# A change to a kernel

A Trainium2 kernel in Tile for eight cores. Each change is traced through the code before it is run; then its result is given, and at the end why.

## The kernel

This version passes the check below.

~~~python
import numpy as np
import ml_dtypes
import concourse.bass as bass
import concourse.tile as tile
from concourse import mybir
F32 = mybir.dt.float32
F16 = mybir.dt.float16
BF = mybir.dt.bfloat16
U32 = mybir.dt.uint32
ACT = mybir.ActivationFunctionType
ALU = mybir.AluOpType
AX = mybir.AxisListType
NCORE = 8
N = 256
C = 128
H = 16
HD = 8
E = 8
F = 352
NCH = E * F // 128
def input_shard_spec():
    return {"L0_attn_x": (("core_a", "core_b", "hbm"), None, None)}
def _const_bf16():
    ident = np.eye(128, dtype=np.float32)
    sel = np.zeros((4, 128, 128), np.float32)
    selr = np.zeros((4, 128, 128), np.float32)
    for g in range(4):
        for j in range(4):
            for d in range(HD):
                h = 4 * g + j
                sel[g, h * HD + d, 32 * j + d] = 1.0
                if d < 4:
                    selr[g, h * HD + d + 4, 32 * j + d] = -1.0
                else:
                    selr[g, h * HD + d - 4, 32 * j + d] = 1.0
    j_ = np.arange(128)[:, None]
    n_ = np.arange(128)[None, :]
    d_qk = np.minimum(n_ - j_, 0).astype(np.float32)
    d_kq = np.minimum(j_ - n_, 0).astype(np.float32)
    aug_s = np.zeros((128, 2, N), np.float32)
    aug_c = np.zeros((128, 2, N), np.float32)
    pos = np.arange(N)
    late = (pos >= 128).astype(np.float32)
    early = 1.0 - late
    for j in range(4):
        aug_s[32 * j + 8, 0] = late
        aug_c[32 * j + 8, 1] = pos * early
        aug_c[32 * j + 9, 0] = -pos * late
        aug_s[32 * j + 9, 1] = early
        aug_c[32 * j + 10, 1] = -1.0
    esel = np.zeros((128, 128), np.float32)
    for p in range(128):
        esel[p // 16, p] = 1.0
    parts = [ident] + list(sel) + list(selr) + [d_qk, d_kq, aug_s.reshape(128, 512), aug_c.reshape(128, 512), esel]
    return np.concatenate(parts, axis=1).astype(ml_dtypes.bfloat16)
def _const_trig():
    inv = 1.0 / 10000.0 ** (np.arange(0, HD, 2, dtype=np.float32) / HD)
    fr = np.arange(N, dtype=np.float32)[:, None] * inv[None, :]
    cos = np.cos(fr).T
    sin = np.sin(fr).T
    rows = np.arange(128) % 4
    sc = HD ** -0.5
    t = np.stack([cos[rows] * sc, cos[rows], sin[rows] * sc, sin[rows]], axis=1)
    return np.ascontiguousarray(t.reshape(128, 4 * N)).astype(np.float32)
def kernel(tc, ins, outs):
    nc = tc.nc
    out = outs[0]
    x_in = ins["L0_attn_x"]
    cb_np = _const_bf16()
    cb_d = nc.inline_tensor(cb_np, name="cb_tab")
    trig_d = nc.inline_tensor(_const_trig(), name="trig_tab")
    with tc.sbuf_pool(name="w", bufs=1) as wp, tc.sbuf_pool(name="s", bufs=2) as sp, \
         tc.psum_pool(name="pu", bufs=2) as pu, tc.psum_pool(name="pv", bufs=2) as pv, \
         tc.psum_pool(name="py", bufs=1) as py:
        xb = wp.tile([128, 2, C], BF, name="xb")
        nc.sync.dma_start(out=xb[:], in_=x_in[0].rearrange("(i p) d -> p i d", p=128))
        cb = wp.tile([128, cb_np.shape[1]], BF, name="cb")
        nc.scalar.dma_start(out=cb[:], in_=cb_d[:, :])
        w1 = wp.tile([128, E * F], BF, name="w1")
        v1 = wp.tile([128, E * F], BF, name="v1")
        w2 = wp.tile([128, NCH, C], BF, name="w2")
        rw = wp.tile([128, E], BF, name="rw")
        nc.gpsimd.dma_start(out=rw[:], in_=ins["L0_ffn_router_w"][:, :])
        nc.sync.dma_start(out=w1[:].rearrange("d (e f) -> d e f", e=E), in_=ins["L0_ffn_w1"].rearrange("e d f -> d e f"))
        nc.sync.dma_start(out=v1[:].rearrange("d (e f) -> d e f", e=E), in_=ins["L0_ffn_v1"].rearrange("e d f -> d e f"))
        nc.sync.dma_start(out=w2[:], in_=ins["L0_ffn_w2"].rearrange("e f d -> (e f) d").rearrange("(p c) d -> p c d", c=NCH))
        qw = wp.tile([128, 3, C], BF, name="qw")
        nc.scalar.dma_start(out=qw[:], in_=ins["L0_attn_qkv_w"].rearrange("(t p) c -> p t c", p=128))
        pw = wp.tile([128, C], BF, name="pw")
        nc.scalar.dma_start(out=pw[:], in_=ins["L0_attn_proj_w"][:, :])
        rows = wp.tile([1, 2, C], BF, name="rows")
        nc.gpsimd.dma_start(out=rows[:, 0, :], in_=ins["L0_ffn_bias"][None, :])
        nc.gpsimd.dma_start(out=rows[:, 1, :], in_=ins["L0_attn_proj_b"][None, :])
        slp = wp.tile([128, H], BF, name="slp")
        nc.gpsimd.dma_start(out=slp[:], in_=ins["L0_attn_slopes"][None, :].broadcast_to([128, H]))
        slg = wp.tile([128, 4], BF, name="slg")
        for j in range(4):
            nc.gpsimd.dma_start(
                out=slg[32 * j:32 * j + 32, :],
                in_=ins["L0_attn_slopes"].rearrange("(g j) -> j g", j=4)[j:j + 1, :].broadcast_to([32, 4]),
                allow_slow_non_contiguous=True)
        trig = wp.tile([128, 4 * N], F32, name="trig")
        nc.sync.dma_start(out=trig[:], in_=trig_d[:, :])
        o = 0
        ident = cb[:, 0:128]
        sel = [cb[:, 128 + 128 * g:256 + 128 * g] for g in range(4)]
        selr = [cb[:, 640 + 128 * g:768 + 128 * g] for g in range(4)]
        d_qk = cb[:, 1152:1280]
        d_kq = cb[:, 1280:1408]
        aug_s = cb[:, 1408:1920]
        aug_c = cb[:, 1920:2432]
        esel_b = cb[0:8, 2432:2560]
        id16 = wp.tile([128, 128], F16, name="id16")
        nc.vector.tensor_copy(out=id16[:], in_=ident)
        esel = wp.tile([8, 128], F16, name="esel")
        nc.vector.tensor_copy(out=esel[:], in_=esel_b)
        mhalf = wp.tile([128, 2], F32, name="mhalf")
        nc.gpsimd.memset(mhalf[:], -0.5)
        econst = wp.tile([128, 2 * E], F32, name="econst")
        nc.gpsimd.memset(econst[:], float(np.e))
        ones = wp.tile([1, 128], BF, name="ones")
        nc.gpsimd.memset(ones[:], 1.0)
        iot = wp.tile([128, 2, E], F32, name="iot")
        nc.gpsimd.iota(iot[:], pattern=[[0, 2], [1, E]], base=0, channel_multiplier=0, allow_small_or_imprecise_dtypes=True)
        hb = wp.tile([1, C], BF, name="hb")
        nc.scalar.mul(out=hb[:], in_=rows[:, 0, :], mul=0.5)
        xf = wp.tile([128, 2, C], F32, name="xf")
        nc.vector.tensor_copy(out=xf[:], in_=xb[:])
        sl8 = wp.tile([128, H], F32, name="sl8")
        nc.gpsimd.tensor_scalar(out=sl8[:], in0=slp[:], scalar1=8.0, scalar2=None, op0=ALU.mult)
        sg8 = wp.tile([128, 4], F32, name="sg8")
        nc.gpsimd.tensor_scalar(out=sg8[:], in0=slg[:], scalar1=8.0, scalar2=None, op0=ALU.mult)
        sI = wp.tile([128, H, 128], BF, name="sI")
        augs = [wp.tile([128, 512], BF, name=f"aug{g}") for g in range(4)]
        def attn_consts():
            for h in range(H):
                nc.gpsimd.tensor_scalar(out=sI[:, h, :], in0=ident, scalar1=sl8[:, h:h + 1], scalar2=None, op0=ALU.mult)
            for g in range(4):
                nc.vector.scalar_tensor_tensor(out=augs[g][:], in0=aug_s, scalar=sg8[:, g:g + 1], in1=aug_c, op0=ALU.mult, op1=ALU.add)
        wT = wp.tile([128, 4, 128], BF, name="wT")
        def weight_transposes():
            ps = pv.tile([128, 4, 128], BF, tag="v", name="wt_ps")
            for t in range(3):
                nc.tensor.transpose(out=ps[:, t, :], in_=qw[:, t, :], identity=ident)
            nc.tensor.transpose(out=ps[:, 3, :], in_=pw[:], identity=ident)
            nc.vector.tensor_copy(out=wT[:], in_=ps[:])
        def layernorm_T(xt, dst):
            st = sp.tile([128, 2, 6], F32, tag="st", name="st")
            mv = sp.tile([128, 2, 2], F32, tag="mv", name="mv")
            rstd = sp.tile([128, 2], F32, tag="rstd", name="rstd")
            xn = sp.tile([128, 2, C], F16, tag="xn", name="xn")
            for i in range(2):
                nc.vector.bn_stats(out=st[:, i, :], in_=xt[:, i, :])
                nc.vector.bn_aggr(out=mv[:, i, :], in_=st[:, i, :])
            ve = sp.tile([128, 2], F32, tag="ve", name="ve")
            nc.vector.tensor_scalar(out=ve[:], in0=mv[:, :, 1], scalar1=1e-5, scalar2=None, op0=ALU.add)
            nc.gpsimd.tensor_tensor(out=rstd[:], in0=ve[:], in1=mhalf[:], op=ALU.pow)
            ps = pv.tile([128, 2, 128], F16, tag="v", name="lnT")
            for i in range(2):
                nc.vector.tensor_scalar(out=xn[:, i, :], in0=xt[:, i, :], scalar1=mv[:, i, 0:1], scalar2=rstd[:, i:i + 1],
                                        op0=ALU.subtract, op1=ALU.mult)
                nc.tensor.transpose(out=ps[:, i, :], in_=xn[:, i, :], identity=id16[:])
            nc.vector.tensor_copy(out=dst[:].rearrange("p (i t) -> p i t", i=2), in_=ps[:])
        def router(xnT, G):
            lg_ps = pv.tile([128, 2, E], F32, tag="v", name="lg_ps")
            for i in range(2):
                nc.tensor.matmul(out=lg_ps[:, i, :], lhsT=xnT[:, i * 128:(i + 1) * 128], rhs=rw[:], start=(i == 0), stop=(i == 1),
                                 skip_group_check=True)
            lg = sp.tile([128, 2, E], F32, tag="lg", name="lg")
            nc.vector.tensor_copy(out=lg[:], in_=lg_ps[:])
            mx = sp.tile([128, 2, 8], F32, tag="mx", name="mx")
            ix = sp.tile([128, 2, 8], U32, tag="ix", name="ix")
            for i in range(2):
                nc.vector.max(out=mx[:, i, :], in_=lg[:, i, :])
                nc.vector.max_index(out=ix[:, i, :], in_max=mx[:, i, :], in_values=lg[:, i, :])
            z = sp.tile([128, 2, E], F32, tag="z", name="z")
            nc.vector.tensor_tensor(out=z[:], in0=lg[:], in1=mx[:, :, 0:1].broadcast_to([128, 2, E]), op=ALU.subtract)
            ez = sp.tile([128, 2, E], F32, tag="ez", name="ez")
            nc.gpsimd.tensor_tensor(out=ez[:].rearrange("p a b -> p (a b)"), in0=econst[:], in1=z[:].rearrange("p a b -> p (a b)"), op=ALU.pow)
            sm = sp.tile([128, 2], F32, tag="sm", name="sm")
            nc.vector.tensor_reduce(out=sm[:], in_=ez[:], axis=AX.X, op=ALU.add)
            rs = sp.tile([128, 2], F32, tag="rs", name="rs")
            nc.vector.reciprocal(out=rs[:], in_=sm[:])
            ixf = sp.tile([128, 2, 2], F32, tag="ixf", name="ixf")
            nc.vector.tensor_copy(out=ixf[:], in_=ix[:, :, 0:2])
            mk = sp.tile([128, 2, E], F32, tag="mk", name="mk")
            mk2 = sp.tile([128, 2, E], F32, tag="mk2", name="mk2")
            nc.vector.tensor_tensor(out=mk[:], in0=iot[:], in1=ixf[:, :, 0:1].broadcast_to([128, 2, E]), op=ALU.is_equal)
            nc.vector.tensor_tensor(out=mk2[:], in0=iot[:], in1=ixf[:, :, 1:2].broadcast_to([128, 2, E]), op=ALU.is_equal)
            nc.vector.tensor_tensor(out=mk[:], in0=mk[:], in1=mk2[:], op=ALU.add)
            ga = sp.tile([128, 2, E], F32, tag="ga", name="ga")
            nc.vector.tensor_tensor(out=ga[:], in0=ez[:], in1=rs[:].rearrange("p (a o) -> p a o", o=1).broadcast_to([128, 2, E]), op=ALU.mult)
            gt = sp.tile([128, 2, E], F16, tag="gt", name="gt")
            nc.vector.scalar_tensor_tensor(out=gt[:], in0=ga[:], scalar=0.5, in1=mk[:], op0=ALU.mult, op1=ALU.mult)
            gT_ps = pv.tile([8, 2, 128], F16, tag="v", name="gT_ps")
            for i in range(2):
                nc.tensor.transpose(out=gT_ps[:, i, :], in_=gt[:, i, :], identity=id16[:])
            gT = sp.tile([8, 2, 128], F16, tag="gT", name="gT")
            nc.vector.tensor_copy(out=gT[:], in_=gT_ps[:])
            G_ps = pv.tile([128, N], F32, tag="v", name="G_ps")
            nc.tensor.matmul(out=G_ps[:], lhsT=esel[:], rhs=gT[:].rearrange("e i t -> e (i t)"), start=True, stop=True)
            nc.vector.tensor_copy(out=G[:], in_=G_ps[:])
        def ffn(xt, dst):
            xnT = sp.tile([128, N], F16, tag="xnT", name="xnT")
            layernorm_T(xt, xnT)
            G = sp.tile([128, N], BF, tag="G", name="G")
            y = [py.tile([128, 512], F32, tag=f"y{i}", name=f"y{i}") for i in range(2)]
            for i in range(2):
                nc.tensor.matmul(out=y[i][:, 0:C], lhsT=ones[:], rhs=hb[:], start=True, stop=False)
            router(xnT, G)
            blocks = [(b, min(4, NCH - b)) for b in range(0, NCH, 4)]
            hs = []
            for c0, n in blocks:
                u = pu.tile([128, 4, N], F32, tag="u", name="u")
                for k in range(n):
                    nc.tensor.matmul(out=u[:, k, :], lhsT=w1[:, c0 + k::NCH], rhs=xnT[:], start=(k % 2 == 0), stop=True, skip_group_check=True)
                g = sp.tile([128, 4, N], BF, tag="g", name="g", bufs=3)
                nc.scalar.activation(out=g[:, 0:n, :], in_=u[:, 0:n, :], func=ACT.Gelu)
                t = sp.tile([128, 4, N], BF, tag="t", name="t", bufs=3)
                h = sp.tile([128, 4, N], BF, tag="h", name="h", bufs=3)
                for k0 in range(0, n, 2):
                    v = pv.tile([128, 2, N], F32, tag="v", name="v")
                    for k in range(2):
                        nc.tensor.matmul(out=v[:, k, :], lhsT=v1[:, c0 + k0 + k::NCH], rhs=xnT[:], start=(k == 0), stop=True, skip_group_check=True)
                    nc.vector.tensor_tensor(out=t[:, k0:k0 + 2, :], in0=v[:], in1=g[:, k0:k0 + 2, :], op=ALU.mult)
                    eng = nc.gpsimd if k0 == 0 else nc.vector
                    eng.tensor_tensor(out=h[:, k0:k0 + 2, :], in0=t[:, k0:k0 + 2, :],
                                      in1=G[:].rearrange("p (o t) -> p o t", o=1).broadcast_to([128, 2, N]), op=ALU.mult)
                for k in range(n):
                    for i in range(2):
                        nc.tensor.matmul(out=y[i][:, 0:C], lhsT=h[:, k, i * 128:(i + 1) * 128], rhs=w2[:, c0 + k, :],
                                         start=False, stop=(c0 + k == NCH - 1))
            for i in range(2):
                nc.vector.tensor_tensor(out=dst[:, i, :], in0=y[i][:, 0:C], in1=xt[:, i, :], op=ALU.add)
        def attention(xt, dst):
            xnT = sp.tile([128, N], F16, tag="xnT", name="xnT")
            layernorm_T(xt, xnT)
            qk_ps = pv.tile([128, 2, N], F32, tag="v", name="qk_ps")
            for t in range(2):
                nc.tensor.matmul(out=qk_ps[:, t, :], lhsT=wT[:, t, :], rhs=xnT[:], start=(t == 0), stop=True, skip_group_check=True)
            A = sp.tile([128, 512], BF, tag="A", name="A")
            B = sp.tile([128, 512], BF, tag="B", name="B")
            qkf = qk_ps[:].rearrange("p a b -> p (a b)")
            nc.vector.tensor_tensor(out=A[:], in0=qkf, in1=trig[:, 0:512], op=ALU.mult)
            nc.vector.tensor_tensor(out=B[:], in0=qkf, in1=trig[:, 512:1024], op=ALU.mult)
            v_ps = pv.tile([128, 2, C], F32, tag="v", name="v_ps")
            for i in range(2):
                nc.tensor.matmul(out=v_ps[:, i, :], lhsT=xnT[:, i * 128:(i + 1) * 128], rhs=wT[:, 2, :], start=(i == 0), stop=True, skip_group_check=True)
            V = sp.tile([128, 2, H, HD + 1], BF, tag="V", name="V")
            nc.gpsimd.memset(V[:, :, :, HD:HD + 1], 1.0)
            nc.scalar.copy(out=V[:, :, :, 0:HD], in_=v_ps[:].rearrange("p i (h d) -> p i h d", d=HD))
            O_ps = py.tile([128, 2, H, HD + 1], F32, tag="y0", name="O_ps")
            first = [True]
            for g in range(4):
                qk_g_ps = pv.tile([128, 512], F32, tag="v", name="qk_g_ps")
                nc.tensor.matmul(out=qk_g_ps[:], lhsT=sel[g], rhs=A[:], start=True, stop=False)
                nc.tensor.matmul(out=qk_g_ps[:], lhsT=selr[g], rhs=B[:], start=False, stop=True)
                qk = sp.tile([128, 512], BF, tag="qk", name="qk")
                nc.vector.tensor_tensor(out=qk[:], in0=qk_g_ps[:], in1=augs[g][:], op=ALU.add)
                M = sp.tile([128, 2, 128], BF, tag="M", name="M")
                nc.gpsimd.memset(M[:], 0.0)
                Mv = M[:].rearrange("p i (j r) -> p j i r", r=32)
                S = [pu.tile([128, 2, 2, 256], F32, tag="u", name="S") for _ in range(2)]
                for i in range(2):
                    for j in range(4):
                        nc.tensor.matmul(out=S[j // 2][:, j % 2, i, :], lhsT=qk[32 * j:32 * j + 32, i * 128:(i + 1) * 128],
                                         rhs=qk[32 * j:32 * j + 32, 256:512], start=(i == 0), stop=False, skip_group_check=True)
                for j in range(4):
                    for i in range(2):
                        nc.tensor.matmul(out=S[j // 2][:, j % 2, i, i * 128:(i + 1) * 128], lhsT=sI[:, 4 * g + j, :], rhs=d_qk,
                                         start=False, stop=True, skip_group_check=True)
                for jj in range(2):
                    nc.vector.tensor_reduce(out=Mv[:, 2 * jj:2 * jj + 2, :, 10], in_=S[jj][:], axis=AX.X, op=ALU.max)
                Mt = pv.tile([128, 2, 128], BF, tag="v", name="Mt")
                for i in range(2):
                    nc.tensor.transpose(out=Mt[:, i, :], in_=M[:, i, :], identity=ident)
                q2 = sp.tile([128, N], BF, tag="q2", name="q2")
                nc.vector.tensor_tensor(out=q2[:], in0=Mt[:].rearrange("p i t -> p (i t)"), in1=qk[:, 0:256], op=ALU.add)
                T = [pu.tile([128, 2, 2, 256], F32, tag="u", name="T") for _ in range(2)]
                for i in range(2):
                    for j in range(4):
                        nc.tensor.matmul(out=T[j // 2][:, j % 2, i, :], lhsT=qk[32 * j:32 * j + 32, 256 + i * 128:256 + (i + 1) * 128],
                                         rhs=q2[32 * j:32 * j + 32, :], start=(i == 0), stop=False, skip_group_check=True)
                for j in range(4):
                    for i in range(2):
                        nc.tensor.matmul(out=T[j // 2][:, j % 2, i, i * 128:(i + 1) * 128], lhsT=sI[:, 4 * g + j, :], rhs=d_kq,
                                         start=False, stop=True, skip_group_check=True)
                P = sp.tile([128, 4, 2, 256], BF, tag="P", name="P")
                for jj in range(2):
                    nc.scalar.activation(out=P[:, 2 * jj:2 * jj + 2, :, :], in_=T[jj][:], func=ACT.Exp)
                for j in range(4):
                    h = 4 * g + j
                    for i in range(2):
                        for kt in range(2):
                            nc.tensor.matmul(out=O_ps[:, i, h, :], lhsT=P[:, j, kt, i * 128:(i + 1) * 128], rhs=V[:, kt, h, :],
                                             start=first[0], stop=(kt == 1), skip_group_check=True)
                            first[0] = False
            rec = sp.tile([128, 2, H, 1], F32, tag="rec", name="rec")
            nc.vector.reciprocal(out=rec[:], in_=O_ps[:, :, :, HD:HD + 1])
            On = sp.tile([128, 2, C], BF, tag="On", name="On")
            nc.vector.tensor_tensor(out=On[:].rearrange("p i (h d) -> p i h d", d=HD), in0=O_ps[:, :, :, 0:HD],
                                    in1=rec[:].broadcast_to([128, 2, H, HD]), op=ALU.mult)
            OT_ps = pv.tile([128, 2, 128], BF, tag="v", name="OT_ps")
            for i in range(2):
                nc.tensor.transpose(out=OT_ps[:, i, :], in_=On[:, i, :], identity=ident)
            OT = sp.tile([128, 2, 128], BF, tag="OT", name="OT")
            nc.vector.tensor_copy(out=OT[:], in_=OT_ps[:])
            pr = py.tile([128, 2, C], F32, tag="y1", name="pr")
            for i in range(2):
                nc.tensor.matmul(out=pr[:, i, :], lhsT=OT[:, i, :], rhs=wT[:, 3, :], start=(i == 0), stop=False, skip_group_check=True)
                nc.tensor.matmul(out=pr[:, i, :], lhsT=ones[:], rhs=rows[:, 1, :], start=False, stop=True, skip_group_check=True)
            nc.vector.tensor_tensor(out=dst[:], in0=pr[:], in1=xt[:], op=ALU.add)
        x1 = wp.tile([128, 2, C], F32, name="x1")
        x2 = wp.tile([128, 2, C], F32, name="x2")
        mine = wp.tile([128, 2, C], BF, name="mine")
        every = wp.tile([128, NCORE, 2, C], BF, name="every")
        ffn(xf, x1)
        attn_consts()
        weight_transposes()
        attention(x1, x2)
        ffn(x2, mine)
        with tc.collective(replica_groups=[list(range(NCORE))], shared_outs=[every[:]], sems=1) as cc:
            (recv,) = cc.sems
            cc.remote_dma_broadcast_einops(every[:].rearrange("p r i d -> p r (i d)"), mine[:].rearrange("p i d -> p (i d)"),
                                           remote_sem=recv, repeat="R p f -> S p R f")
            cc.wait_inc(recv, 16, acquire=[every[:]])
        nc.sync.dma_start(out=out.rearrange("r (i p) d -> p r i d", p=128), in_=every[:])
~~~

## The check

Each version is built for the chip and then run in the instruction-level simulator with its race detector on. The run must end, and the outputs must be finite and agree with the reference within bounds. A version can fail by a data race, a semaphore race, a deadlock, NaN or inf, wrong values, a read of memory that it has not written, or a refusal by the build. The simulator fills memory that was never written with NaN and refuses most reads of bytes that still belong to an earlier tile. Tile gives a tile its slot at its first write; tiles of one tag take their slots in the order in which the code first writes them, while other ready work may be reordered; a deadlock over slots is found when the kernel is built.

## Change 1, to the kernel above

~~~diff
--- before.py
+++ after.py
@@ -68,26 +68,31 @@
     x_in = ins["L0_attn_x"]
     cb_np = _const_bf16()
     cb_d = nc.inline_tensor(cb_np, name="cb_tab")
+    c16_np = np.zeros((128, 256), np.float16)
+    c16_np[:, 0:128] = np.eye(128)
+    for p in range(128):
+        c16_np[p // 16, 128 + p] = 1.0
+    c16_d = nc.inline_tensor(c16_np, name="c16_tab")
     trig_d = nc.inline_tensor(_const_trig(), name="trig_tab")
     with tc.sbuf_pool(name="w", bufs=1) as wp, tc.sbuf_pool(name="s", bufs=2) as sp, \
          tc.psum_pool(name="pu", bufs=2) as pu, tc.psum_pool(name="pv", bufs=2) as pv, \
          tc.psum_pool(name="py", bufs=1) as py:
         xb = wp.tile([128, 2, C], BF, name="xb")
         nc.sync.dma_start(out=xb[:], in_=x_in[0].rearrange("(i p) d -> p i d", p=128))
-        cb = wp.tile([128, cb_np.shape[1]], BF, name="cb")
-        nc.scalar.dma_start(out=cb[:], in_=cb_d[:, :])
+        c16 = wp.tile([128, 256], F16, name="c16")
+        nc.scalar.dma_start(out=c16[:], in_=c16_d[:, :])
         w1 = wp.tile([128, E * F], BF, name="w1")
         v1 = wp.tile([128, E * F], BF, name="v1")
         w2 = wp.tile([128, NCH, C], BF, name="w2")
         rw = wp.tile([128, E], BF, name="rw")
-        nc.gpsimd.dma_start(out=rw[:], in_=ins["L0_ffn_router_w"][:, :])
         nc.sync.dma_start(out=w1[:].rearrange("d (e f) -> d e f", e=E), in_=ins["L0_ffn_w1"].rearrange("e d f -> d e f"))
+        nc.scalar.dma_start(out=rw[:], in_=ins["L0_ffn_router_w"][:, :])
         nc.sync.dma_start(out=v1[:].rearrange("d (e f) -> d e f", e=E), in_=ins["L0_ffn_v1"].rearrange("e d f -> d e f"))
         nc.sync.dma_start(out=w2[:], in_=ins["L0_ffn_w2"].rearrange("e f d -> (e f) d").rearrange("(p c) d -> p c d", c=NCH))
         qw = wp.tile([128, 3, C], BF, name="qw")
-        nc.scalar.dma_start(out=qw[:], in_=ins["L0_attn_qkv_w"].rearrange("(t p) c -> p t c", p=128))
+        nc.sync.dma_start(out=qw[:], in_=ins["L0_attn_qkv_w"].rearrange("(t p) c -> p t c", p=128))
         pw = wp.tile([128, C], BF, name="pw")
-        nc.scalar.dma_start(out=pw[:], in_=ins["L0_attn_proj_w"][:, :])
+        nc.sync.dma_start(out=pw[:], in_=ins["L0_attn_proj_w"][:, :])
         rows = wp.tile([1, 2, C], BF, name="rows")
         nc.gpsimd.dma_start(out=rows[:, 0, :], in_=ins["L0_ffn_bias"][None, :])
         nc.gpsimd.dma_start(out=rows[:, 1, :], in_=ins["L0_attn_proj_b"][None, :])
@@ -99,9 +104,10 @@
                 out=slg[32 * j:32 * j + 32, :],
                 in_=ins["L0_attn_slopes"].rearrange("(g j) -> j g", j=4)[j:j + 1, :].broadcast_to([32, 4]),
                 allow_slow_non_contiguous=True)
+        cb = wp.tile([128, cb_np.shape[1]], BF, name="cb")
+        nc.sync.dma_start(out=cb[:], in_=cb_d[:, :])
         trig = wp.tile([128, 4 * N], F32, name="trig")
         nc.sync.dma_start(out=trig[:], in_=trig_d[:, :])
-        o = 0
         ident = cb[:, 0:128]
         sel = [cb[:, 128 + 128 * g:256 + 128 * g] for g in range(4)]
         selr = [cb[:, 640 + 128 * g:768 + 128 * g] for g in range(4)]
@@ -109,23 +115,23 @@
         d_kq = cb[:, 1280:1408]
         aug_s = cb[:, 1408:1920]
         aug_c = cb[:, 1920:2432]
-        esel_b = cb[0:8, 2432:2560]
-        id16 = wp.tile([128, 128], F16, name="id16")
-        nc.vector.tensor_copy(out=id16[:], in_=ident)
-        esel = wp.tile([8, 128], F16, name="esel")
-        nc.vector.tensor_copy(out=esel[:], in_=esel_b)
-        mhalf = wp.tile([128, 2], F32, name="mhalf")
-        nc.gpsimd.memset(mhalf[:], -0.5)
-        econst = wp.tile([128, 2 * E], F32, name="econst")
-        nc.gpsimd.memset(econst[:], float(np.e))
+        id16 = c16[:, 0:128]
+        esel = c16[0:8, 128:256]
+        nc.scalar.preload_act_table_set("natural_log_exp_and_others")
+        junk = wp.tile([128, 512], BF, name="junk")
+        nc.vector.memset(junk[:], 0.0)
         ones = wp.tile([1, 128], BF, name="ones")
-        nc.gpsimd.memset(ones[:], 1.0)
+        nc.vector.memset(ones[:], 1.0)
+        epsc = wp.tile([128, 1], F32, name="epsc")
+        nc.vector.memset(epsc[:], 1e-5)
         iot = wp.tile([128, 2, E], F32, name="iot")
         nc.gpsimd.iota(iot[:], pattern=[[0, 2], [1, E]], base=0, channel_multiplier=0, allow_small_or_imprecise_dtypes=True)
         hb = wp.tile([1, C], BF, name="hb")
-        nc.scalar.mul(out=hb[:], in_=rows[:, 0, :], mul=0.5)
-        xf = wp.tile([128, 2, C], F32, name="xf")
-        nc.vector.tensor_copy(out=xf[:], in_=xb[:])
+        nc.gpsimd.tensor_scalar(out=hb[:], in0=rows[:, 0, :], scalar1=0.5, scalar2=None, op0=ALU.mult)
+        def warm(k, n=512):
+            wt = pv.tile([128, 512], F32, tag="v", name="warm")
+            for _ in range(k):
+                nc.tensor.matmul(out=wt[:, 0:n], lhsT=junk[:, 0:128], rhs=junk[:, 0:n], start=True, stop=True)
         sl8 = wp.tile([128, H], F32, name="sl8")
         nc.gpsimd.tensor_scalar(out=sl8[:], in0=slp[:], scalar1=8.0, scalar2=None, op0=ALU.mult)
         sg8 = wp.tile([128, 4], F32, name="sg8")
@@ -152,16 +158,16 @@
             for i in range(2):
                 nc.vector.bn_stats(out=st[:, i, :], in_=xt[:, i, :])
                 nc.vector.bn_aggr(out=mv[:, i, :], in_=st[:, i, :])
-            ve = sp.tile([128, 2], F32, tag="ve", name="ve")
-            nc.vector.tensor_scalar(out=ve[:], in0=mv[:, :, 1], scalar1=1e-5, scalar2=None, op0=ALU.add)
-            nc.gpsimd.tensor_tensor(out=rstd[:], in0=ve[:], in1=mhalf[:], op=ALU.pow)
+            lnv = sp.tile([128, 2], F32, tag="lnv", name="lnv")
+            nc.scalar.activation(out=lnv[:], in_=mv[:, :, 1], func=ACT.Ln, bias=epsc[:])
+            nc.scalar.activation(out=rstd[:], in_=lnv[:], func=ACT.Exp, scale=-0.5)
             ps = pv.tile([128, 2, 128], F16, tag="v", name="lnT")
             for i in range(2):
                 nc.vector.tensor_scalar(out=xn[:, i, :], in0=xt[:, i, :], scalar1=mv[:, i, 0:1], scalar2=rstd[:, i:i + 1],
                                         op0=ALU.subtract, op1=ALU.mult)
-                nc.tensor.transpose(out=ps[:, i, :], in_=xn[:, i, :], identity=id16[:])
+                nc.tensor.transpose(out=ps[:, i, :], in_=xn[:, i, :], identity=id16)
             nc.vector.tensor_copy(out=dst[:].rearrange("p (i t) -> p i t", i=2), in_=ps[:])
-        def router(xnT, G):
+        def router(xnT):
             lg_ps = pv.tile([128, 2, E], F32, tag="v", name="lg_ps")
             for i in range(2):
                 nc.tensor.matmul(out=lg_ps[:, i, :], lhsT=xnT[:, i * 128:(i + 1) * 128], rhs=rw[:], start=(i == 0), stop=(i == 1),
@@ -175,8 +181,14 @@
                 nc.vector.max_index(out=ix[:, i, :], in_max=mx[:, i, :], in_values=lg[:, i, :])
             z = sp.tile([128, 2, E], F32, tag="z", name="z")
             nc.vector.tensor_tensor(out=z[:], in0=lg[:], in1=mx[:, :, 0:1].broadcast_to([128, 2, E]), op=ALU.subtract)
+            th = sp.tile([128, 2, E], F32, tag="th", name="th")
+            nc.scalar.activation(out=th[:], in_=z[:], func=ACT.Tanh, scale=0.5)
+            den = sp.tile([128, 2, E], F32, tag="den", name="den")
+            nc.vector.tensor_scalar(out=den[:], in0=th[:], scalar1=-1.0, scalar2=1.0, op0=ALU.mult, op1=ALU.add)
+            rden = sp.tile([128, 2, E], F32, tag="rden", name="rden")
+            nc.vector.reciprocal(out=rden[:], in_=den[:])
             ez = sp.tile([128, 2, E], F32, tag="ez", name="ez")
-            nc.gpsimd.tensor_tensor(out=ez[:].rearrange("p a b -> p (a b)"), in0=econst[:], in1=z[:].rearrange("p a b -> p (a b)"), op=ALU.pow)
+            nc.vector.scalar_tensor_tensor(out=ez[:], in0=th[:], scalar=1.0, in1=rden[:], op0=ALU.add, op1=ALU.mult)
             sm = sp.tile([128, 2], F32, tag="sm", name="sm")
             nc.vector.tensor_reduce(out=sm[:], in_=ez[:], axis=AX.X, op=ALU.add)
             rs = sp.tile([128, 2], F32, tag="rs", name="rs")
@@ -192,44 +204,96 @@
             nc.vector.tensor_tensor(out=ga[:], in0=ez[:], in1=rs[:].rearrange("p (a o) -> p a o", o=1).broadcast_to([128, 2, E]), op=ALU.mult)
             gt = sp.tile([128, 2, E], F16, tag="gt", name="gt")
             nc.vector.scalar_tensor_tensor(out=gt[:], in0=ga[:], scalar=0.5, in1=mk[:], op0=ALU.mult, op1=ALU.mult)
+            return gt
+        def gate_bcast(gt, G):
             gT_ps = pv.tile([8, 2, 128], F16, tag="v", name="gT_ps")
             for i in range(2):
-                nc.tensor.transpose(out=gT_ps[:, i, :], in_=gt[:, i, :], identity=id16[:])
+                nc.tensor.transpose(out=gT_ps[:, i, :], in_=gt[:, i, :], identity=id16)
             gT = sp.tile([8, 2, 128], F16, tag="gT", name="gT")
             nc.vector.tensor_copy(out=gT[:], in_=gT_ps[:])
             G_ps = pv.tile([128, N], F32, tag="v", name="G_ps")
-            nc.tensor.matmul(out=G_ps[:], lhsT=esel[:], rhs=gT[:].rearrange("e i t -> e (i t)"), start=True, stop=True)
+            nc.tensor.matmul(out=G_ps[:], lhsT=esel, rhs=gT[:].rearrange("e i t -> e (i t)"), start=True, stop=True)
             nc.vector.tensor_copy(out=G[:], in_=G_ps[:])
         def ffn(xt, dst):
             xnT = sp.tile([128, N], F16, tag="xnT", name="xnT")
             layernorm_T(xt, xnT)
+            nc.scalar.preload_act_table_set("gelu_and_others")
             G = sp.tile([128, N], BF, tag="G", name="G")
-            y = [py.tile([128, 512], F32, tag=f"y{i}", name=f"y{i}") for i in range(2)]
-            for i in range(2):
-                nc.tensor.matmul(out=y[i][:, 0:C], lhsT=ones[:], rhs=hb[:], start=True, stop=False)
-            router(xnT, G)
+            Gb = G[:].rearrange("p (o t) -> p o t", o=1).broadcast_to([128, 2, N])
+            gt = router(xnT)
             blocks = [(b, min(4, NCH - b)) for b in range(0, NCH, 4)]
-            hs = []
-            for c0, n in blocks:
+            nb = len(blocks)
+            y = [None, None]
+            gs = [None] * nb
+            hs = [None] * nb
+            ts = [None] * nb
+            def u_stage(s):
+                c0, n = blocks[s]
                 u = pu.tile([128, 4, N], F32, tag="u", name="u")
                 for k in range(n):
                     nc.tensor.matmul(out=u[:, k, :], lhsT=w1[:, c0 + k::NCH], rhs=xnT[:], start=(k % 2 == 0), stop=True, skip_group_check=True)
-                g = sp.tile([128, 4, N], BF, tag="g", name="g", bufs=3)
+                g = sp.tile([128, 4, N], BF, tag="g", name="g", bufs=4)
                 nc.scalar.activation(out=g[:, 0:n, :], in_=u[:, 0:n, :], func=ACT.Gelu)
-                t = sp.tile([128, 4, N], BF, tag="t", name="t", bufs=3)
-                h = sp.tile([128, 4, N], BF, tag="h", name="h", bufs=3)
+                gs[s] = g
+            def v_stage(s):
+                c0, n = blocks[s]
+                g = gs[s]
+                t = sp.tile([128, 4, N], BF, tag="t", name="t", bufs=4)
+                h = sp.tile([128, 4, N], BF, tag="h", name="h", bufs=4)
+                hs[s] = h
                 for k0 in range(0, n, 2):
                     v = pv.tile([128, 2, N], F32, tag="v", name="v")
                     for k in range(2):
                         nc.tensor.matmul(out=v[:, k, :], lhsT=v1[:, c0 + k0 + k::NCH], rhs=xnT[:], start=(k == 0), stop=True, skip_group_check=True)
-                    nc.vector.tensor_tensor(out=t[:, k0:k0 + 2, :], in0=v[:], in1=g[:, k0:k0 + 2, :], op=ALU.mult)
-                    eng = nc.gpsimd if k0 == 0 else nc.vector
-                    eng.tensor_tensor(out=h[:, k0:k0 + 2, :], in0=t[:, k0:k0 + 2, :],
-                                      in1=G[:].rearrange("p (o t) -> p o t", o=1).broadcast_to([128, 2, N]), op=ALU.mult)
+                    if k0 == 2 and s in (1, 2, 3):
+                        vb = sp.tile([128, 2, N], BF, tag="vb", name="vb", bufs=3)
+                        nc.scalar.copy(out=vb[:], in_=v[:])
+                        nc.vector.tensor_tensor(out=t[:, k0:k0 + 2, :], in0=vb[:], in1=g[:, k0:k0 + 2, :], op=ALU.mult)
+                    else:
+                        nc.vector.tensor_tensor(out=t[:, k0:k0 + 2, :], in0=v[:], in1=g[:, k0:k0 + 2, :], op=ALU.mult)
+                ts[s] = t
+            def gate_stage(s):
+                c0, n = blocks[s]
+                for k0 in range(0, n, 2):
+                    eng = nc.gpsimd if k0 == 0 and s < nb - 1 else nc.vector
+                    eng.tensor_tensor(out=hs[s][:, k0:k0 + 2, :], in0=ts[s][:, k0:k0 + 2, :], in1=Gb, op=ALU.mult)
+            def y_stage(s):
+                c0, n = blocks[s]
+                if s == 0:
+                    for i in range(2):
+                        y[i] = py.tile([128, 512], F32, tag=f"y{i}", name=f"y{i}")
                 for k in range(n):
                     for i in range(2):
-                        nc.tensor.matmul(out=y[i][:, 0:C], lhsT=h[:, k, i * 128:(i + 1) * 128], rhs=w2[:, c0 + k, :],
-                                         start=False, stop=(c0 + k == NCH - 1))
+                        nc.tensor.matmul(out=y[i][:, 0:C], lhsT=hs[s][:, k, i * 128:(i + 1) * 128], rhs=w2[:, c0 + k, :],
+                                         start=(s == 0 and k == 0), stop=(c0 + k == NCH - 1))
+                if s == 0:
+                    for i in range(2):
+                        nc.tensor.matmul(out=y[i][:, 0:C], lhsT=ones[:], rhs=hb[:], start=False, stop=False)
+            u_stage(0)
+            u_stage(1)
+            v_stage(0)
+            u_stage(2)
+            v_stage(1)
+            gate_bcast(gt, G)
+            gate_stage(0)
+            gate_stage(1)
+            u_stage(3)
+            y_stage(0)
+            v_stage(2)
+            gate_stage(2)
+            u_stage(4)
+            y_stage(1)
+            v_stage(3)
+            gate_stage(3)
+            u_stage(5)
+            y_stage(2)
+            v_stage(4)
+            gate_stage(4)
+            y_stage(3)
+            v_stage(5)
+            gate_stage(5)
+            y_stage(4)
+            y_stage(5)
             for i in range(2):
                 nc.vector.tensor_tensor(out=dst[:, i, :], in0=y[i][:, 0:C], in1=xt[:, i, :], op=ALU.add)
         def attention(xt, dst):
@@ -314,11 +378,13 @@
         x2 = wp.tile([128, 2, C], F32, name="x2")
         mine = wp.tile([128, 2, C], BF, name="mine")
         every = wp.tile([128, NCORE, 2, C], BF, name="every")
-        ffn(xf, x1)
-        attn_consts()
-        weight_transposes()
-        attention(x1, x2)
-        ffn(x2, mine)
+        with tc.manual_schedule(engines={mybir.EngineType.PE, mybir.EngineType.Activation}):
+            warm(8)
+            ffn(xb, x1)
+            weight_transposes()
+            attn_consts()
+            attention(x1, x2)
+            ffn(x2, mine)
         with tc.collective(replica_groups=[list(range(NCORE))], shared_outs=[every[:]], sems=1) as cc:
             (recv,) = cc.sems
             cc.remote_dma_broadcast_einops(every[:].rearrange("p r i d -> p r (i d)"), mine[:].rearrange("p i d -> p (i d)"),
~~~

### Trace

1. The hunks, in order.
- A `c16_np` float16 table (128x256: identity, then the expert selector) becomes the DRAM constant `c16_d`.
- `c16` (512 B per partition) loads on the scalar queue, and `cb` moves later onto sync. `rw` moves from gpsimd to scalar; `qw` and `pw` move from scalar to sync.
- `id16` and `esel` become slices of `c16`. `mhalf`, `econst` and `xf` go. `junk`, `epsc`, `warm` (tag `v`) and a table preload arrive. `hb` moves from ScalarE to gpsimd.
- `layernorm_T` gets rstd from Ln then Exp on ScalarE.
- `router` returns `gt` and computes exp through Tanh. `gate_bcast` is split off.
- `ffn` is software-pipelined into u, v, gate and y stages. Tags `g`, `t`, `h` get 4 slots, and the new `vb` gets 3. `y0`/`y1` are first written in `y_stage(0)`.
- The body runs under `manual_schedule` for PE and Activation, with `warm(8)` first, `xb` as the FFN input and the weight transposes before `attn_consts`.

2. Constants. `id16 = c16[:, 0:128]` is F16 and holds `np.eye(128)`. `esel = c16[0:8, 128:256]` has row p//16 set at column p, the mapping the old `_const_bf16` used. Both are written by `nc.scalar.dma_start(out=c16[:], ...)` before any use. The call sites dropped `[:]`, since the names are already slices. Partition starts are 0 for `esel` and `gT`. `cb` still has its writer before `ident`, `sel` and `aug_s` are read. This closes.

3. Removed names. Does anything still read `mhalf`, `econst`, `xf` or `esel_b`? The pow calls that used the first two are replaced, `ffn(xf, x1)` is now `ffn(xb, x1)`, and `esel_b` went with its copy. `o = 0` had no reader.

4. DMA engines. The Trainium skill says casting during a DMA needs the gpsimd queue. `rw` is BF and now loads from scalar, so is the DRAM dtype also BF? The printed lines do not give the router weight's dtype. `xb`, `w1`, `v1` and `w2` already go through sync into BF tiles, and `qw` and `pw` through scalar, so those inputs are bf16. A differing dtype for the router weight alone is a small remaining risk. `c16` is F16 to F16.

5. BF input to the first FFN. `bn_stats` and `tensor_scalar` read `xb` as bf16, and statistics stay in F32 tiles. The VectorE computes in fp32, so `xf`, an exact widening, gave the same numbers. The last add takes `y[i]` F32 from PSUM and `xb` from SBUF, one PSUM operand only. This closes.

6. Layernorm. `lnv = Ln(var + 1e-5)`, with bias `epsc[:]` of [128,1] written by `nc.vector.memset(epsc[:], 1e-5)`. Then `rstd = Exp(-0.5*lnv)`, which is (var+eps)^-0.5. The argument is positive, so there is no NaN. Exp's error of some hundred ULP is around 1e-5 relative, below the F16 rounding of `xn`.

7. Softmax. With th = tanh(z/2), `den` = 1 - th and `ez` = (1+th)/(1-th) = e^z. z = lg - max is at most 0, so th lies in (-1, 0] and den in [1, 2]: no division by zero. The maximum gives ez = 1, so `sm` is at least 1. For very negative z, 1+th loses relative accuracy, but the weight is then tiny. Selection still uses `max_index` on `lg`, unchanged.

8. Activation tables. Does the preload of `gelu_and_others` leave Tanh, Copy or the later Ln without a table? The Trainium skill says a compiler pass puts a load before every activation that needs one. Both preloaded set names appear there as shipped sets, so a preload that does not cover a function costs time rather than correctness.

9. PSUM space. `u` is 4x256 fp32 = 4 KiB, two banks, times 2 slots = 4 banks. Tag `v` is 2 banks, and `y0`, `y1` one each: 8 in all, as before. `warm` writes [128,512] F32, exactly one bank of `v`, with N = 512.

10. Stage indices. NCH = 8*352/128 = 22, so the blocks are (0,4),(4,4),(8,4),(12,4),(16,4),(20,2) and nb = 6.
- All of `u_stage(0..5)`, `v_stage(0..5)`, `gate_stage(0..5)` and `y_stage(0..5)` appear once each.
- Trip 0: `gs[0]` is set by u0 before v0, and `hs[0]`/`ts[0]` by v0 before gate0.
- Middle trip 3: u3, v3, gate3, y3 in that order.
- Last trip 5: n = 2, only k0 = 0; the vector engine gates columns 0:2 and y5 reads k = 0, 1. The columns never written, 2:4, are not read.

11. Accumulation. For each i, `start=(s == 0 and k == 0)` is the first matmul into its own bank y{i}; the next three chunks and the bias come with start False. Could the scheduler move the bias ahead of the start? PE is in the manual list, so code order holds; PSUM writes land in issue order. `stop` fires at chunk 21, the last issued. Bias enters once. The sum is unchanged.

12. Slot cycle. Taking the whole program order as a serial schedule:
- u0 and u1 fill both `u` slots; u2 needs gelu(0), which on ScalarE comes after Tanh. Tanh needs `lg`, whose matmuls precede u0 on PE. Closed.
- v0's tiles are drained by vector before the next needs a slot. For s = 1..3 the second tile is drained by `nc.scalar.copy`, which follows gelu(2) (for s = 1); gelu(2) needs u2, which PE issues before v1. For s = 2 the copy follows gelu(3), and u3 precedes v2. For s = 3, gelu(4) is likewise fed before v3.
- `gate_bcast` takes `gT_ps`, then `G_ps`, each drained by a vector copy that needs only earlier work.
- Live `g`, `t` and `h` tiles never exceed about two in code order, against four slots.
- y0 needs the gating, which needs G; G's producers precede y0 on PE.
No tile waits for a release that code order puts after it.

13. `G` and `Gb`. `Gb` is an access pattern made before `G` is written, but its first reader is `gate_stage(0)`, after `gate_bcast(gt, G)`; Tile tracks the tile's accesses at each instruction. Closed by that call order.

14. Warm-up. `junk` is fully zeroed by vector before the eight matmuls, so no NaN is read. The tile has no reader, and its release depends on its writers alone; the `v` tile that next takes its slot waits on PE itself.

15. Attention under fixed order. S pairs fill `u`, vector reductions free them, T pairs follow, Exp frees those, then O matmuls. `y0`/`y1` are reused for `O_ps` and `pr` after the first FFN's adds, and the second FFN's `y` after attention's reads. `first[0]` relies on PE order, now pinned. `weight_transposes` needs `qw`, `pw` and `ident`, all loaded by DMA, and runs before attention's use of `wT`.

16. gpsimd operands. `hb` reads `rows` in SBUF, `h` reads `t` and `G` in SBUF; none is in PSUM. `vb` is written by ScalarE and read with `g` by vector, all BF SBUF. SBUF growth is about 10 KiB on tiles far from 208 KiB.

17. Weighing. No certain fault was found. The riskiest new access is the `y` accumulation with its bias after the start, closed by the pinned PE order with `start=(s == 0 and k == 0)`. What is left is the unseen dtype of the router weight and the builder's handling of `manual_schedule` and the preload. The forecast is a pass.

Verdict before the run: it passes the check (chance of passing: 83 in 100).

### Result

The version passed the check.

## Why change 1 passed

A near version read memory that it had not written, or went out of bounds:

~~~text
concourse.bass_interp.WorkerFailure: Worker process crashed during simulation: 1 (exit code 1), 2 (exit code 1), 3 (exit code 1), 4 (exit code 1), 5 (exit code 1), 6 (exit code 1), 7 (exit code 1), 8 (exit code 1)
Worker 1 raised RuntimeError: Attempt to read data for sbuf tensor G_194 (id: 42) accessed memory that's uninitialized
(The other workers' errors are in this exception's `raised`, and on stderr.)
~~~

From that version to this one:

~~~diff
--- before.py
+++ after.py
@@ -227,4 +227,5 @@
             gs = [None] * nb
             hs = [None] * nb
+            ts = [None] * nb
             def u_stage(s):
                 c0, n = blocks[s]
@@ -251,6 +252,10 @@
                     else:
                         nc.vector.tensor_tensor(out=t[:, k0:k0 + 2, :], in0=v[:], in1=g[:, k0:k0 + 2, :], op=ALU.mult)
+                ts[s] = t
+            def gate_stage(s):
+                c0, n = blocks[s]
+                for k0 in range(0, n, 2):
                     eng = nc.gpsimd if k0 == 0 and s < nb - 1 else nc.vector
-                    eng.tensor_tensor(out=h[:, k0:k0 + 2, :], in0=t[:, k0:k0 + 2, :], in1=Gb, op=ALU.mult)
+                    eng.tensor_tensor(out=hs[s][:, k0:k0 + 2, :], in0=ts[s][:, k0:k0 + 2, :], in1=Gb, op=ALU.mult)
             def y_stage(s):
                 c0, n = blocks[s]
@@ -271,15 +276,21 @@
             v_stage(1)
             gate_bcast(gt, G)
+            gate_stage(0)
+            gate_stage(1)
             u_stage(3)
             y_stage(0)
             v_stage(2)
+            gate_stage(2)
             u_stage(4)
             y_stage(1)
             v_stage(3)
+            gate_stage(3)
             u_stage(5)
             y_stage(2)
             v_stage(4)
+            gate_stage(4)
             y_stage(3)
             v_stage(5)
+            gate_stage(5)
             y_stage(4)
             y_stage(5)
~~~

The easiest place to break is the gate tile `G`. Its only writer is `nc.vector.tensor_copy(out=G[:], in_=G_ps[:])` in `gate_bcast`. The pipelined `ffn` calls that after `v_stage(0)` and `v_stage(1)`, while the old kernel filled `G` inside `router` before any block.

In the near version the multiply by `Gb` stood inside `v_stage`, so `v_stage(0)` and `v_stage(1)` read `G` in code that precedes its write. Tile takes dependencies from the accesses in the order the code makes them, so a read with no earlier write has nothing to wait for. The run reported `G_194` as "uninitialized", which fits these reads.

This version keeps the product with `g` in `v_stage`, saves it with `ts[s] = t`, and moves the multiply by `Gb` to `gate_stage`. `gate_stage(0)` and `gate_stage(1)` follow `gate_bcast(gt, G)`, so every read of `G` has its writer ahead of it in code. Making `Gb` early is harmless: it is only an access pattern.

The delay costs slots: two `t` tiles wait for the gate, against `bufs=4`. `h` is first written in `gate_stage`, so it takes no slot before then, and each `y_stage(s)` comes after its `gate_stage(s)`.

On a chip. No chip run of this version is shown, and a pass in the simulator leaves that open.

The trace in hindsight. The forecast was right. Step 13 of the trace decided it: "`Gb` is an access pattern made before `G` is written, but its first reader is `gate_stage(0)`, after `gate_bcast(gt, G)`", and the near run bears it out. The last step named the `y` accumulation as riskiest, though the near failure was at `G`. The pass settles the doubts left in steps 4 and 17: the router weight's dtype on the scalar queue, `manual_schedule` and the preload.

To carry over. When a pipelined rewrite moves a tile's only write later, list every read of that tile in code order, reads through a view made earlier included, and check that each comes after the write.
